# A change to a kernel

A Trainium2 kernel in Tile for eight cores. Each change is traced through the code before it is run; then its result is given, and at the end why.

## The inputs

From the reference program:

~~~python
kernel_name = 'mk_cond_resid_d4_seqx_r2_3bbf1d'
~~~

The reference program's inputs, by name, type and shape, before any split over the cores:

~~~text
x: bfloat16 [128, 128, 2048]
cond_128: bfloat16 [128, 128]
fside_S_0: bfloat16 [128]
L0_cond_weight: bfloat16 [128, 32, 9]
L0_cond_c_weight: bfloat16 [128, 128]
L1_cond_W0: bfloat16 [128, 128]
L1_cond_b0: bfloat16 [128]
L1_cond_W1: bfloat16 [128, 128]
L1_cond_b1: bfloat16 [128]
L1_cond_W2: bfloat16 [128, 8]
L1_cond_b2: bfloat16 [8]
L1_cond_weight: bfloat16 [8, 128, 128, 1]
L1_cond_bias_k: bfloat16 [8, 128]
L2_cond_weight: bfloat16 [128, 32, 9]
L2_cond_c_weight: bfloat16 [128, 128]
L3_cond_W0: bfloat16 [128, 128]
L3_cond_b0: bfloat16 [128]
L3_cond_W1: bfloat16 [128, 128]
L3_cond_b1: bfloat16 [128]
L3_cond_W2: bfloat16 [128, 8]
L3_cond_b2: bfloat16 [8]
L3_cond_weight: bfloat16 [8, 128, 128, 1]
L3_cond_bias_k: bfloat16 [8, 128]
~~~

## The kernel

This version passes the check below.

~~~python
from contextlib import ExitStack
import ml_dtypes
import numpy as np
import concourse.bass as bass
import concourse.tile as tile
from concourse import mybir
from concourse.kernels.custom_comms.operand import get_peer_info
from concourse.libnrt import PhysicalAddress, logical_to_physical_core_id
BF = mybir.dt.bfloat16
F32 = mybir.dt.float32
ACT = mybir.ActivationFunctionType
ALU = mybir.AluOpType
AX = mybir.AxisListType
ENG = mybir.EngineType
R = 8
W = R - 1
ARRIVAL = (0, 1, 3, 4, 2, 5, 6)
C = 128
L = 2048
T = 9
H = 4
SEG = 512
ALL_STEPS = 4
STEPS = 18
TWICE = ALL_STEPS + W * STEPS - 128
SPARE = W - 2
NRX = 4
NX = 3
HALVES = (((0, 1032), (1032, 1016)), ((0, 1024), (1024, 1024)))
def input_shard_spec():
    return {}
def _constants():
    ident = np.eye(128, dtype=np.float32)
    p = np.arange(128)
    rep = (p[:, None] % 32 == p[None, :] % 32).astype(np.float32)
    quad = (p[:, None] // 32 == np.arange(4)[None, :]).astype(np.float32)
    return np.concatenate([ident, rep, quad], axis=1).astype(ml_dtypes.bfloat16)
def _core(rank_logical):
    return PhysicalAddress.from_phys(logical_to_physical_core_id(rank_logical))
def kernel(tc, ins, outs):
    with ExitStack() as es:
        es.enter_context(tc.manual_schedule(engines={ENG.PE, ENG.Activation, ENG.DVE, ENG.SP, ENG.Pool}))
        _kernel(tc, es, ins, outs)
def _kernel(tc, es, ins, outs):
    nc = tc.nc
    out = outs[0]
    x = ins["x"]
    groups = [list(range(R))]
    pid = nc.sync.partition_id()
    first = nc.s_assert_within(
        STEPS * pid - (STEPS - ALL_STEPS) * ((pid + W) // R) - TWICE * (pid // W), 0, 128 - STEPS,
        skip_runtime_bounds_check_because="partition_id is in range(8)",
    )
    const = es.enter_context(tc.sbuf_pool(name="const", bufs=1))
    work = es.enter_context(tc.sbuf_pool(name="work", bufs=2))
    zpool = es.enter_context(tc.sbuf_pool(name="z", bufs=3))
    psum = es.enter_context(tc.psum_pool(name="psum", bufs=1))
    rx = [const.tile([128, W, L], BF, name=f"rx{i}") for i in range(NRX)]
    xt = [const.tile([128, L + 2 * H], BF, name=f"x{i}") for i in range(NX)]
    x2t = [const.tile([128, L + 2 * H], BF, name=f"xm{i}") for i in range(2)]
    def bank(which, k):
        return psum.tile([128, 512], F32, name=f"ps{which}{k}")
    def banks(which):
        return [bank(which, k) for k in range(4)]
    def load(eng, name, shape, src):
        t = const.tile(shape, BF, name=name)
        eng.dma_start(out=t[:], in_=src)
        return t
    def load_x(s):
        def go():
            nc.sync.dma_start(
                out=xt[s % NX][:, H:H + L],
                in_=x[bass.ds(first + s, 1)].rearrange("b p l -> p (b l)"),
            )
        if s < ALL_STEPS:
            go()
        else:
            with tc.If(pid != 0):
                go()
    def sends(s):
        return [k for k in ARRIVAL if k != SPARE or s < STEPS - TWICE]
    def row(v):
        return v.rearrange("(a n) -> a n", a=1)
    layer = ("L1", "L3")
    convs = ("L0", "L2")
    wl, cw, wk, mlp = [None] * 2, [None] * 2, [None] * 2, {}
    def load_wl(eng, j):
        wl[j] = load(eng, f"wl{j}", [32, 4, 32 * T], ins[f"{convs[j]}_cond_weight"].rearrange("(g o) i t -> o g (i t)", g=4))
    def load_cw(eng, j):
        cw[j] = load(eng, f"cw{j}", [128, 128], ins[f"{convs[j]}_cond_c_weight"][:, :])
    def load_wk(eng, j):
        wk[j] = load(eng, f"wk{j}", [128, 8, 128], ins[f"{layer[j]}_cond_weight"].rearrange("k o i a -> o k (i a)"))
    def load_w(eng, nm, j):
        v = ins[f"{layer[j]}_cond_{nm}"]
        mlp[nm, j] = load(eng, f"{nm}_{j}", list(v.shape), v[:, :])
    def load_b(eng, nm, j):
        v = ins[f"{layer[j]}_cond_{nm}"]
        mlp[nm, j] = load(eng, f"{nm}_{j}", [1, v.shape[0]], row(v))
    for j in range(2):
        load_b(nc.gpsimd, "b0", j)
    fs = load(nc.gpsimd, "fs", [128, 1], ins["fside_S_0"].rearrange("(n a) -> n a", a=1))
    for j in range(2):
        load_b(nc.gpsimd, "b1", j)
    load_cw(nc.gpsimd, 0)
    for j in range(2):
        load_b(nc.gpsimd, "b2", j)
    for j in range(2):
        load_w(nc.gpsimd, "bias_k", j)
    cst = load(nc.scalar, "cst", [128, 260], nc.inline_tensor(_constants(), name="own_consts")[:, :])
    ident = cst[:, 0:128]
    rep = cst[:, 128:256]
    quad = cst[:, 256:260]
    load_wl(nc.scalar, 0)
    load_w(nc.scalar, "W0", 0)
    load_w(nc.scalar, "W1", 0)
    cond = const.tile([STEPS, C], BF, name="cond")
    nc.sync.dma_start(out=cond[:], in_=ins["cond_128"][bass.ds(first, STEPS), :])
    load_w(nc.sync, "W0", 1)
    load_w(nc.sync, "W1", 1)
    load_w(nc.sync, "W2", 0)
    load_w(nc.sync, "W2", 1)
    load_wk(nc.sync, 0)
    load_x(0)
    load_wl(nc.sync, 1)
    load_cw(nc.sync, 1)
    load_wk(nc.sync, 1)
    load_x(1)
    tiny = const.tile([1, STEPS], BF, name="tiny")
    warm = const.tile([128, 512], BF, name="warm")
    ones = const.tile([1, STEPS], BF, name="ones")
    nc.vector.memset(ones[:], 1.0)
    nc.vector.memset(warm[:], 0.0)
    nc.scalar.activation(tiny[:], ones[:], ACT.Gelu)
    for t in (*xt, *x2t):
        nc.vector.memset(t[:, 0:H], 0.0)
        nc.vector.memset(t[:, H + L:], 0.0)
    load_x(2)
    diag = const.tile([128, 4, 128], BF, name="diag")
    nc.vector.memset(diag[:], 0.0)
    for g in range(4):
        nc.vector.tensor_copy(diag[:, g, 32 * g:32 * g + 32], ident[:, 32 * g:32 * g + 32])
    wc = [const.tile([128, T, 32], BF, name=f"wc{j}") for j in range(2)]
    cwr = [const.tile([128, 4, 4, 32], BF, name=f"cwr{j}") for j in range(2)]
    cbias = [const.tile([128, 4, STEPS], F32, name=f"cb{j}") for j in range(2)]
    wt = [const.tile([128, 2, 512], BF, name=f"wt{j}") for j in range(2)]
    cT = const.tile([128, STEPS], BF, name="cT")
    arep = const.tile([STEPS, 16, 32], BF, name="arep")
    abc = const.tile([128, 4, STEPS], F32, name="abc")
    aT = const.tile([8, 2, STEPS], BF, name="aT")
    mbias = const.tile([128, 2, STEPS], F32, name="mbias")
    mm = nc.tensor.matmul
    def conv_weights(j, ps):
        v = wl[j][:].rearrange("o g (i t) -> o g i t", t=T)
        for t in range(T):
            o = ps[:, 32 * t:32 * t + 32]
            mm(o, v[:, :, :, t], ident[0:32, 0:32], start=True, stop=t != H)
            if t == H:
                mm(o, rep[0:32, :], ident[0:32, 0:32], start=False, stop=True)
    def conv_weights_out(j, ps):
        nc.vector.tensor_copy(wc[j][:].rearrange("p t o -> p (t o)"), ps)
    def ctx_weights(j, ps):
        mm(ps, cw[j][:], ident, start=True, stop=True)
    def ctx_weights_out(j, ps):
        if j:
            narrow = const.tile([128, 128], BF, name="narrow")
            nc.scalar.copy(narrow[:], ps)
            ps = narrow[:]
        dup = ps.rearrange("p (g o) -> p g o", g=4).unsqueeze(2).to_broadcast([128, 4, 4, 32])
        (nc.gpsimd if j else nc.vector).tensor_copy(cwr[j][:], dup)
    def conv_bias(j, ps, extra=None):
        for g in range(4):
            mm(ps[:, STEPS * g:STEPS * (g + 1)], cwr[j][:, g].rearrange("p c o -> p (c o)"), cT[:], start=True, stop=True)
        if extra:
            extra()
            nc.vector.tensor_copy(side[:], p1[:, 500:504])
        nc.vector.tensor_tensor(cbias[j][:], ps.rearrange("p (g s) -> p g s", g=4), side[:].unsqueeze(2).to_broadcast([128, 4, STEPS]), ALU.add)
    def mix_weights(j, ps):
        for h in range(2):
            for q in range(4):
                mm(ps[h][32 * q:32 * q + 32, :], rep[:, 32 * q:32 * q + 32], diag[:].rearrange("p g o -> p (g o)"),
                   start=True, stop=False, tile_position=(0, 32 * q))
            for g in range(4):
                for q in range(4):
                    mm(ps[h][32 * q:32 * q + 32, 128 * g:128 * g + 128], wk[j][:, 4 * h + q, 32 * g:32 * g + 32], ident,
                       start=False, stop=g == 3, tile_position=(0, 32 * q))
    def mix_weights_out(j, ps):
        nc.vector.tensor_copy(wt[j][:, 0], ps[0][:])
        nc.scalar.copy(wt[j][:, 1], ps[1][:])
    acc, y, m, x2 = {}, {}, {}, {}
    def span(j, half):
        return (0, L) if half is None else HALVES[j][half]
    def taps(s, j, w, lo=0, hi=T, half=None):
        if lo == 0:
            acc[s, j, half] = banks(w)
        src = x2[s] if j else xt[s % NX]
        ps = acc[s, j, half]
        at, n = span(j, half)
        n //= 4
        for t in range(lo, hi):
            for g in range(4):
                for c in range(4):
                    mm(
                        ps[g][32 * c:32 * c + 32, 0:n],
                        wc[j][32 * g:32 * g + 32, t],
                        src[32 * g:32 * g + 32, at + n * c + t:at + n * c + t + n],
                        start=t == 0, stop=t == T - 1, tile_position=(32 * g, 32 * c),
                    )
    def conv_out(s, j, gs=range(4), half=None):
        ps = acc[s, j, half]
        n = span(j, half)[1] // 4
        if gs[0] == 0:
            y[s, j, half] = work.tile([128, 4, SEG], BF, name=f"y{j}")
        for g in gs:
            b = cbias[j][:, g, s:s + 1]
            o = y[s, j, half][:, g, 0:n]
            if g % 2:
                nc.scalar.activation(o, ps[g][:, 0:n], ACT.Identity, bias=b)
            else:
                nc.vector.tensor_scalar_add(o, ps[g][:, 0:n], b)
    def select(s, j):
        sel = work.tile([128, 2, 128], BF, name=f"sel{j}")
        for h in range(2):
            nc.vector.tensor_scalar(sel[:, h], rep, abc[:, 2 * j + h, s:s + 1], None, ALU.mult)
        return sel
    def aggregate(s, j, ps, sel=None, after=None, dve=False):
        sel = sel or select(s, j)
        for h in range(2):
            mm(ps, sel[:, h], wt[j][:, h], start=h == 0, stop=h == 1)
        if after:
            after()
        m[s, j] = mt = work.tile([128, 4, 128], BF, name=f"m{j}")
        mt = mt[:].rearrange("p g o -> p (g o)")
        if dve:
            nc.vector.tensor_copy(mt, ps)
        else:
            nc.scalar.copy(mt, ps)
    def conv(s, j, w):
        taps(s, j, w, 0, 6)
        aggregate(s, j, bank(w ^ 1, 0)[:])
        taps(s, j, w, 6, T)
        conv_out(s, j)
        if j == 0 and s + NX < STEPS:
            load_x(s + NX)
    def mix(s, j, w, half=None, parts=1):
        at, n = span(j, half)
        n //= 4
        if j:
            if half != 1 or parts == 2:
                outz[s] = zpool.tile([128, L], BF, name="z")
            dst = outz[s]
        else:
            x2[s] = x2t[s % 2]
            dst = x2[s][:, H:H + L]
        yy, mt = y.pop((s, j, half)), m[s, j]
        ps = banks(w)
        for g in range(4):
            for c in range(4):
                mm(
                    ps[c][:, 0:n], mt[32 * c:32 * c + 32, g], yy[32 * c:32 * c + 32, g, 0:n],
                    start=g == 0, stop=g == 3, tile_position=(32 * c, 0),
                )
        b = mbias[:, j, s:s + 1]
        for c in range(4):
            o = dst[:, at + n * c:at + n * c + n]
            if c % 2:
                nc.scalar.activation(o, ps[c][:, 0:n], ACT.Identity, bias=b)
            else:
                nc.vector.tensor_scalar_add(o, ps[c][:, 0:n], b)
        if j and parts == 2:
            emit(s, outz[s], half)
        elif j and half != 0:
            emit(s, outz[s])
    outz = {}
    cc = es.enter_context(tc.collective(replica_groups=groups, shared_outs=[b[:] for b in rx], sems=W * (NRX + 1) + NRX // 2))
    def credit(s):
        return cc.sems[W * (NRX + 1) + s % NRX // 2]
    def emit(s, z, half=None):
        at, n = span(1, half)
        b = rx[s % NRX]
        u = NRX if half else s % NRX
        slots = cc.sems[W * u:W * (u + 1)]
        for arm in tc.SwitchCoreId([ENG.Pool], n=128):
            r = arm.logical % R
            if r == 0:
                if s == 0 and not half:
                    cc.wait_entry_barrier(synchronizes=[])
                if 0 < s <= STEPS - NRX and s % 2 == 0:
                    old = [(s - 2) % NRX, (s - 1) % NRX]
                    for k in sends(s + NRX - 2):
                        p = get_peer_info(arm.pa, _core(arm.logical + 1 + k))
                        lanes = [1 << i for i in range(16) if p.peer_dma_mask >> i & 1]
                        cc.remote_sem_update(credit(s - 2), pid=p.peer_pid, routing_id=p.peer_routing_id,
                                             dma_engine_mask=lanes[(W * (s // 2) + k) % len(lanes)], release=[rx[o][:, k] for o in old])
                for k in sends(s):
                    lanes = get_peer_info(_core(arm.logical + 1 + k), arm.pa).peer_dma_mask.bit_count()
                    cc.wait_inc(slots[k], lanes, acquire=[b[:, k, at:at + n]])
            elif r - 1 in sends(s):
                if s >= NRX and s % 2 == 0:
                    cc.wait_inc(credit(s), 1, block_collective=True)
                p = get_peer_info(arm.pa, _core(arm.logical - r))
                cc.remote_dma(b[:, r - 1, at:at + n], z[:, at:at + n], remote_sem=slots[r - 1], pid=p.peer_pid,
                              routing_id=p.peer_routing_id, dma_engine_mask=p.peer_dma_mask)
        with tc.If(pid == 0):
            if s < ALL_STEPS:
                nc.sync.dma_start(out=out[s, :, at:at + n], in_=z[:, at:at + n])
            for k in sends(s):
                nc.sync.dma_start(out=out[ALL_STEPS + STEPS * k - TWICE * (k == W - 1) + s, :, at:at + n], in_=b[:, k, at:at + n])
    p0, p1, *p23 = banks(1)
    at = 32 * T
    def area(n):
        nonlocal at
        at += n
        return p0[:, at - n:at]
    def busy(n):
        for k in range(n):
            mm(p23[0][:], warm[:, 0:128], warm[:], start=True, stop=True)
    busy(9)
    ps = area(STEPS)
    mm(ps, cond[:], ident[0:STEPS, 0:STEPS], start=True, stop=True)
    nc.vector.tensor_copy(cT[:], ps)
    def hidden(nm, bn, h):
        ps = area(2 * STEPS)
        new = const.tile([128, 2, STEPS], BF, name=f"h{nm}")
        for j in range(2):
            o = ps[:, STEPS * j:STEPS * (j + 1)]
            mm(o, mlp[nm, j][:], h[j], start=True, stop=False)
            mm(o, mlp[bn, j][:], ones[:], start=False, stop=True)
        nc.scalar.activation(new[:].rearrange("p j s -> p (j s)"), ps, ACT.Gelu)
        return [new[:, j] for j in range(2)]
    busy(1)
    h = hidden("W0", "b0", [cT[:], cT[:]])
    conv_weights(0, p1[:, 0:32 * T])
    ctx_weights(0, p1[:, 288:416])
    conv_weights_out(0, p1[:, 0:32 * T])
    ctx_weights_out(0, p1[:, 288:416])
    h = hidden("W1", "b1", h)
    nc.scalar.activation(tiny[:], h[1][0:1], ACT.Exp)
    busy(1)
    logits = area(16)[0:STEPS]
    for j in range(2):
        o = logits[:, 8 * j:8 * j + 8]
        mm(o, h[j], mlp["W2", j][:], start=True, stop=False)
        mm(o, ones[:], mlp["b2", j][:], start=False, stop=True)
    nmax = const.tile([STEPS, 2], F32, name="nmax")
    sums = const.tile([STEPS, 2], F32, name="sums")
    rs = const.tile([STEPS, 2], F32, name="rs")
    att = const.tile([STEPS, 2, 8], F32, name="att")
    nc.vector.tensor_reduce(nmax[:], logits.rearrange("s (j k) -> s j k", j=2), AX.X, ALU.max, negate=True)
    for j in range(2):
        nc.scalar.activation(att[:, j], logits[:, 8 * j:8 * j + 8], ACT.Exp, bias=nmax[:, j:j + 1], accum_out=sums[:, j:j + 1])
    fsq = const.tile([128, 4], BF, name="fsq")
    side = const.tile([128, 4], F32, name="side")
    nc.gpsimd.tensor_tensor(fsq[:], quad, fs[:].to_broadcast([128, 4]), ALU.mult)
    conv_bias(0, p1[:, 416:416 + 4 * STEPS], lambda: mm(p1[:, 500:504], rep, fsq[:], start=True, stop=True))
    mix_weights(0, p23)
    mix_weights_out(0, p23)
    spread = area(4 * STEPS)
    def replicate(j):
        nc.vector.tensor_scalar(arep[:, 8 * j:8 * j + 8], att[:, j].unsqueeze(2).to_broadcast([STEPS, 8, 32]), rs[:, j:j + 1], None, ALU.mult)
    def broadcast(j):
        lo, hi = 2 * STEPS * j, 2 * STEPS * (j + 1)
        for q in range(2 * j, 2 * j + 2):
            mm(spread[:, STEPS * q:STEPS * (q + 1)], arep[:, 4 * q:4 * q + 4].rearrange("s k i -> s (k i)"), ident[0:STEPS, 0:STEPS], start=True, stop=True)
        nc.vector.tensor_copy(abc[:].rearrange("p q s -> p (q s)")[:, lo:hi], spread[:, lo:hi])
    nc.vector.reciprocal(rs[:], sums[:])
    replicate(0)
    taps(0, 0, 0, 0, 6, half=0)
    broadcast(0)
    sel = select(0, 0)
    replicate(1)
    taps(0, 0, 0, 6, T, half=0)
    conv_out(0, 0, half=0)
    ps = area(2 * STEPS)
    for j in range(2):
        mm(ps[0:8, STEPS * j:STEPS * (j + 1)], arep[:, 8 * j:8 * j + 8, 0], ident[0:STEPS, 0:STEPS], start=True, stop=True)
    nc.vector.tensor_copy(aT[:].rearrange("k j s -> k (j s)"), ps[0:8])
    aggregate(0, 0, p23[0][:], sel)
    conv_weights(1, p1[:, 0:32 * T])
    ctx_weights(1, p1[:, 288:416])
    ps = p0[:, 0:2 * STEPS]
    for j in range(2):
        mm(ps[:, STEPS * j:STEPS * (j + 1)], mlp["bias_k", j][:], aT[:, j], start=True, stop=True)
    nc.vector.tensor_copy(mbias[:].rearrange("p j s -> p (j s)"), ps)
    ctx_weights_out(1, p1[:, 288:416])
    conv_weights_out(1, p1[:, 0:32 * T])
    mix(0, 0, 0, half=0)
    broadcast(1)
    mix_weights(1, p23)
    conv_bias(1, p0[:, 64:64 + 4 * STEPS])
    mix_weights_out(1, p23)
    sel = select(0, 1)
    taps(0, 1, 0, 0, 6, half=0)
    aggregate(0, 1, p1[:], sel)
    taps(0, 1, 0, 6, T, half=0)
    conv_out(0, 1, half=0)
    sel = select(1, 0)
    taps(0, 0, 1, half=1)
    load_x(3)
    conv_out(0, 0, (0, 1), half=1)
    mix(0, 1, 0, half=0, parts=2)
    conv_out(0, 0, (2, 3), half=1)
    aggregate(1, 0, bank(0, 0)[:], sel)
    mix(0, 0, 1, half=1)
    taps(1, 0, 0, half=0)
    taps(0, 1, 1, half=1)
    conv_out(1, 0, half=0)
    mix(1, 0, 0, half=0)
    conv_out(0, 1, half=1)
    mix(0, 1, 1, half=1, parts=2)
    sel = select(1, 1)
    taps(1, 0, 0, half=1)
    load_x(4)
    conv_out(1, 0, half=1)
    taps(1, 1, 1, half=0)
    mix(1, 0, 0, half=1)
    conv_out(1, 1, half=0)
    aggregate(1, 1, bank(1, 0)[:], sel)
    taps(1, 1, 0, half=1)
    mix(1, 1, 1, half=0)
    conv_out(1, 1, half=1)
    mix(1, 1, 0, half=1)
    conv(2, 0, 1)
    mix(2, 0, 1)
    conv(2, 1, 1)
    conv(3, 0, 0)
    mix(2, 1, 1)
    mix(3, 0, 0)
    for s in range(4, STEPS):
        conv(s, 0, 0)
        conv(s - 1, 1, 1)
        mix(s, 0, 0)
        mix(s - 1, 1, 1)
    conv(STEPS - 1, 1, 0)
    mix(STEPS - 1, 1, 1)
~~~

## The check

Each version is built for the chip and then run in the instruction-level simulator with its race detector on. The run must end, and the outputs must be finite and agree with the reference within bounds. A version can fail by a data race, a semaphore race, a deadlock, NaN or inf, wrong values, a read of memory that it has not written, or a refusal by the build. The simulator fills memory that was never written with NaN and refuses most reads of bytes that still belong to an earlier tile. Tile gives a tile its slot at its first write; tiles of one tag take their slots in the order in which the code first writes them, while other ready work may be reordered; a deadlock over slots is found when the kernel is built.

## Change 1, to the kernel above

~~~diff
--- before.py
+++ after.py
@@ -30,11 +30,10 @@
 def input_shard_spec():
     return {}
 def _constants():
-    ident = np.eye(128, dtype=np.float32)
-    p = np.arange(128)
-    rep = (p[:, None] % 32 == p[None, :] % 32).astype(np.float32)
-    quad = (p[:, None] // 32 == np.arange(4)[None, :]).astype(np.float32)
-    return np.concatenate([ident, rep, quad], axis=1).astype(ml_dtypes.bfloat16)
+    p = np.arange(128)[:, None]
+    q = np.arange(128)[None, :]
+    cols = [p == q, p % 32 == q % 32, p % 64 == q % 64, p // 64 == np.arange(2), p // 32 % 2 == np.arange(2)]
+    return np.concatenate([c.astype(np.float32) for c in cols], axis=1).astype(ml_dtypes.bfloat16)
 def _core(rank_logical):
     return PhysicalAddress.from_phys(logical_to_physical_core_id(rank_logical))
 def kernel(tc, ins, outs):
@@ -96,23 +95,21 @@
     def load_b(eng, nm, j):
         v = ins[f"{layer[j]}_cond_{nm}"]
         mlp[nm, j] = load(eng, f"{nm}_{j}", [1, v.shape[0]], row(v))
-    for j in range(2):
-        load_b(nc.gpsimd, "b0", j)
+    for nm in ("b0", "b1", "b2"):
+        for j in range(2):
+            load_b(nc.gpsimd, nm, j)
     fs = load(nc.gpsimd, "fs", [128, 1], ins["fside_S_0"].rearrange("(n a) -> n a", a=1))
     for j in range(2):
-        load_b(nc.gpsimd, "b1", j)
-    load_cw(nc.gpsimd, 0)
-    for j in range(2):
-        load_b(nc.gpsimd, "b2", j)
-    for j in range(2):
         load_w(nc.gpsimd, "bias_k", j)
-    cst = load(nc.scalar, "cst", [128, 260], nc.inline_tensor(_constants(), name="own_consts")[:, :])
+    cst = load(nc.scalar, "cst", [128, 388], nc.inline_tensor(_constants(), name="own_consts")[:, :])
     ident = cst[:, 0:128]
     rep = cst[:, 128:256]
-    quad = cst[:, 256:260]
+    rep64 = cst[:, 256:384]
+    pair = cst[:, 384:386]
     load_wl(nc.scalar, 0)
     load_w(nc.scalar, "W0", 0)
     load_w(nc.scalar, "W1", 0)
+    load_cw(nc.scalar, 0)
     cond = const.tile([STEPS, C], BF, name="cond")
     nc.sync.dma_start(out=cond[:], in_=ins["cond_128"][bass.ds(first, STEPS), :])
     load_w(nc.sync, "W0", 1)
@@ -135,13 +132,15 @@
         nc.vector.memset(t[:, 0:H], 0.0)
         nc.vector.memset(t[:, H + L:], 0.0)
     load_x(2)
+    gm = const.tile([128, 2], F32, name="gm")
+    nc.vector.tensor_copy(gm[:], cst[:, 386:388])
     diag = const.tile([128, 4, 128], BF, name="diag")
     nc.vector.memset(diag[:], 0.0)
     for g in range(4):
         nc.vector.tensor_copy(diag[:, g, 32 * g:32 * g + 32], ident[:, 32 * g:32 * g + 32])
-    wc = [const.tile([128, T, 32], BF, name=f"wc{j}") for j in range(2)]
-    cwr = [const.tile([128, 4, 4, 32], BF, name=f"cwr{j}") for j in range(2)]
-    cbias = [const.tile([128, 4, STEPS], F32, name=f"cb{j}") for j in range(2)]
+    wc = [const.tile([128, T, 64], BF, name=f"wc{j}") for j in range(2)]
+    cwr = [const.tile([128, 2, 2, 64], BF, name=f"cwr{j}") for j in range(2)]
+    cbias = [const.tile([128, 2, STEPS], F32, name=f"cb{j}") for j in range(2)]
     wt = [const.tile([128, 2, 512], BF, name=f"wt{j}") for j in range(2)]
     cT = const.tile([128, STEPS], BF, name="cT")
     arep = const.tile([STEPS, 16, 32], BF, name="arep")
@@ -157,7 +156,9 @@
             if t == H:
                 mm(o, rep[0:32, :], ident[0:32, 0:32], start=False, stop=True)
     def conv_weights_out(j, ps):
-        nc.vector.tensor_copy(wc[j][:].rearrange("p t o -> p (t o)"), ps)
+        v = ps.rearrange("p (t o) -> p t o", t=T)
+        for g in range(2):
+            nc.vector.tensor_scalar(wc[j][:, :, 32 * g:32 * g + 32], v, gm[:, g:g + 1], None, ALU.mult)
     def ctx_weights(j, ps):
         mm(ps, cw[j][:], ident, start=True, stop=True)
     def ctx_weights_out(j, ps):
@@ -165,24 +166,20 @@
             narrow = const.tile([128, 128], BF, name="narrow")
             nc.scalar.copy(narrow[:], ps)
             ps = narrow[:]
-        dup = ps.rearrange("p (g o) -> p g o", g=4).unsqueeze(2).to_broadcast([128, 4, 4, 32])
+        dup = ps.rearrange("p (r o) -> p r o", r=2).unsqueeze(2).to_broadcast([128, 2, 2, 64])
         (nc.gpsimd if j else nc.vector).tensor_copy(cwr[j][:], dup)
     def conv_bias(j, ps, extra=None):
-        for g in range(4):
-            mm(ps[:, STEPS * g:STEPS * (g + 1)], cwr[j][:, g].rearrange("p c o -> p (c o)"), cT[:], start=True, stop=True)
+        for r in range(2):
+            mm(ps[:, STEPS * r:STEPS * (r + 1)], cwr[j][:, r].rearrange("p c o -> p (c o)"), cT[:], start=True, stop=True)
         if extra:
             extra()
-            nc.vector.tensor_copy(side[:], p1[:, 500:504])
-        nc.vector.tensor_tensor(cbias[j][:], ps.rearrange("p (g s) -> p g s", g=4), side[:].unsqueeze(2).to_broadcast([128, 4, STEPS]), ALU.add)
+            nc.vector.tensor_copy(side[:], p1[:, 500:502])
+        nc.vector.tensor_tensor(cbias[j][:], ps.rearrange("p (r s) -> p r s", r=2), side[:].unsqueeze(2).to_broadcast([128, 2, STEPS]), ALU.add)
     def mix_weights(j, ps):
         for h in range(2):
-            for q in range(4):
-                mm(ps[h][32 * q:32 * q + 32, :], rep[:, 32 * q:32 * q + 32], diag[:].rearrange("p g o -> p (g o)"),
-                   start=True, stop=False, tile_position=(0, 32 * q))
+            mm(ps[h][:], rep, diag[:].rearrange("p g o -> p (g o)"), start=True, stop=False)
             for g in range(4):
-                for q in range(4):
-                    mm(ps[h][32 * q:32 * q + 32, 128 * g:128 * g + 128], wk[j][:, 4 * h + q, 32 * g:32 * g + 32], ident,
-                       start=False, stop=g == 3, tile_position=(0, 32 * q))
+                mm(ps[h][:, 128 * g:128 * g + 128], wk[j][:, 4 * h:4 * h + 4, 32 * g:32 * g + 32], ident, start=False, stop=g == 3)
     def mix_weights_out(j, ps):
         nc.vector.tensor_copy(wt[j][:, 0], ps[0][:])
         nc.scalar.copy(wt[j][:, 1], ps[1][:])
@@ -197,43 +194,42 @@
         at, n = span(j, half)
         n //= 4
         for t in range(lo, hi):
-            for g in range(4):
-                for c in range(4):
-                    mm(
-                        ps[g][32 * c:32 * c + 32, 0:n],
-                        wc[j][32 * g:32 * g + 32, t],
-                        src[32 * g:32 * g + 32, at + n * c + t:at + n * c + t + n],
-                        start=t == 0, stop=t == T - 1, tile_position=(32 * g, 32 * c),
-                    )
+            for b in range(2):
+                for r in range(2):
+                    for c in range(2):
+                        col = at + n * (2 * b + c) + t
+                        mm(
+                            ps[2 * r + b][64 * c:64 * c + 64, 0:n],
+                            wc[j][64 * r:64 * r + 64, t],
+                            src[64 * r:64 * r + 64, col:col + n],
+                            start=t == 0, stop=t == T - 1, tile_position=(64 * r, 64 * c),
+                        )
     def conv_out(s, j, gs=range(4), half=None):
         ps = acc[s, j, half]
         n = span(j, half)[1] // 4
         if gs[0] == 0:
             y[s, j, half] = work.tile([128, 4, SEG], BF, name=f"y{j}")
         for g in gs:
-            b = cbias[j][:, g, s:s + 1]
+            b = cbias[j][:, g // 2, s:s + 1]
             o = y[s, j, half][:, g, 0:n]
             if g % 2:
                 nc.scalar.activation(o, ps[g][:, 0:n], ACT.Identity, bias=b)
             else:
                 nc.vector.tensor_scalar_add(o, ps[g][:, 0:n], b)
     def select(s, j):
-        sel = work.tile([128, 2, 128], BF, name=f"sel{j}")
+        sel = work.tile([128, 2, 32], BF, name=f"sel{j}")
         for h in range(2):
-            nc.vector.tensor_scalar(sel[:, h], rep, abc[:, 2 * j + h, s:s + 1], None, ALU.mult)
+            nc.vector.tensor_scalar(sel[:, h], rep[:, 0:32], abc[:, 2 * j + h, s:s + 1], None, ALU.mult)
         return sel
-    def aggregate(s, j, ps, sel=None, after=None, dve=False):
+    def aggregate(s, j, ps, sel=None):
         sel = sel or select(s, j)
+        ps = ps[:, 0:256]
         for h in range(2):
-            mm(ps, sel[:, h], wt[j][:, h], start=h == 0, stop=h == 1)
-        if after:
-            after()
-        m[s, j] = mt = work.tile([128, 4, 128], BF, name=f"m{j}")
-        mt = mt[:].rearrange("p g o -> p (g o)")
-        if dve:
-            nc.vector.tensor_copy(mt, ps)
-        else:
-            nc.scalar.copy(mt, ps)
+            v = wt[j][:, h].rearrange("p (r g o) -> p r g o", r=2, g=2)
+            for q in range(4):
+                mm(ps[32 * q:32 * q + 32, :], sel[:, h], v[:, :, q % 2], start=h == 0, stop=h == 1, tile_position=(0, 32 * q))
+        m[s, j] = mt = work.tile([128, 2, 128], BF, name=f"m{j}")
+        nc.scalar.copy(mt[:].rearrange("p r o -> p (r o)"), ps)
     def conv(s, j, w):
         taps(s, j, w, 0, 6)
         aggregate(s, j, bank(w ^ 1, 0)[:])
@@ -253,12 +249,13 @@
             dst = x2[s][:, H:H + L]
         yy, mt = y.pop((s, j, half)), m[s, j]
         ps = banks(w)
-        for g in range(4):
-            for c in range(4):
-                mm(
-                    ps[c][:, 0:n], mt[32 * c:32 * c + 32, g], yy[32 * c:32 * c + 32, g, 0:n],
-                    start=g == 0, stop=g == 3, tile_position=(32 * c, 0),
-                )
+        for b in range(2):
+            for r in range(2):
+                for c in range(2):
+                    mm(
+                        ps[2 * b + c][:, 0:n], mt[64 * c:64 * c + 64, r], yy[64 * c:64 * c + 64, 2 * r + b, 0:n],
+                        start=r == 0, stop=r == 1, tile_position=(64 * c, 0),
+                    )
         b = mbias[:, j, s:s + 1]
         for c in range(4):
             o = dst[:, at + n * c:at + n * c + n]
@@ -348,10 +345,10 @@
     nc.vector.tensor_reduce(nmax[:], logits.rearrange("s (j k) -> s j k", j=2), AX.X, ALU.max, negate=True)
     for j in range(2):
         nc.scalar.activation(att[:, j], logits[:, 8 * j:8 * j + 8], ACT.Exp, bias=nmax[:, j:j + 1], accum_out=sums[:, j:j + 1])
-    fsq = const.tile([128, 4], BF, name="fsq")
-    side = const.tile([128, 4], F32, name="side")
-    nc.gpsimd.tensor_tensor(fsq[:], quad, fs[:].to_broadcast([128, 4]), ALU.mult)
-    conv_bias(0, p1[:, 416:416 + 4 * STEPS], lambda: mm(p1[:, 500:504], rep, fsq[:], start=True, stop=True))
+    fsq = const.tile([128, 2], BF, name="fsq")
+    side = const.tile([128, 2], F32, name="side")
+    nc.gpsimd.tensor_tensor(fsq[:], pair, fs[:].to_broadcast([128, 2]), ALU.mult)
+    conv_bias(0, p1[:, 416:416 + 2 * STEPS], lambda: mm(p1[:, 500:502], rep64, fsq[:], start=True, stop=True))
     mix_weights(0, p23)
     mix_weights_out(0, p23)
     spread = area(4 * STEPS)
@@ -386,7 +383,7 @@
     mix(0, 0, 0, half=0)
     broadcast(1)
     mix_weights(1, p23)
-    conv_bias(1, p0[:, 64:64 + 4 * STEPS])
+    conv_bias(1, p0[:, 64:64 + 2 * STEPS])
     mix_weights_out(1, p23)
     sel = select(0, 1)
     taps(0, 1, 0, 0, 6, half=0)
~~~

### Trace

1. The hunks in order.
 - `_constants` becomes five column blocks of widths 128, 128, 128, 2 and 2.
 - Loads: the Pool bias loads are reordered, `cst` becomes `[128, 388]`, `quad` goes, `rep64` and `pair` come, and `load_cw(…, 0)` moves to the ACT queue.
 - New F32 tile `gm`, from `cst[:, 386:388]`.
 - `wc` becomes `[128, T, 64]`, `cwr` `[128, 2, 2, 64]`, `cbias` `[128, 2, STEPS]`.
 - `conv_weights_out` is two masked `tensor_scalar`; `ctx_weights_out` and `conv_bias` go from 4 groups to 2 pairs.
 - `mix_weights` uses full 128-column matmuls.
 - `taps` uses 64×64 tiles into bank `2 * r + b`.
 - `conv_out` indexes the bias by `g // 2`; `sel` shrinks to 32 columns.
 - `aggregate` writes four column tiles of 256 columns; `m` becomes `[128, 2, 128]`.
 - `mix` uses 64-row tiles into bank `2 * b + c`.
 - `fsq` and `side` become two columns wide, and the `conv_bias` areas shrink to 36 columns.
 No semaphore, collective, `rx` or output DMA line is touched.

2. Constants. Widths sum to 388, matching `[128, 388]`. `ident` is 0:128, `rep` 128:256, `rep64` 256:384, `pair` 384:386, mask 386:388. `p // 32 % 2` parses as `(p // 32) % 2`, so `gm[p, g]` is 1 when p's 32-block is the g-th of its pair. `p // 64 == np.arange(2)` broadcasts to `[128, 2]`. No remaining line reads `quad`.

3. Loads. `cw[0]` is first read by `ctx_weights(0, …)`, long after the ACT-queue DMA is issued; Tile supplies the wait. The ACT queue has no earlier wait that depends on `cw[0]`. `fs` is read by the Pool multiply into `fsq`, SBUF only, so no PSUM operand lands on Pool. Closed.

4. Conv weights. `conv_weights` leaves `ps[(g i), 32t + o]`. The new lines `nc.vector.tensor_scalar(wc[j][:, :, 32 * g:32 * g + 32], v, gm[:, g:g + 1], None, ALU.mult)` read 288 PSUM columns as `[128, 9, 32]` and write `[128, 9, 32]` for g = 0, 1. Together these fill all 64 columns. Row p = 32 has `gm` = (0, 1), so columns 0:32 are zero and 32:64 hold its weights: a block-diagonal 64×64 for each pair. The scalar is `[128, 1]` F32 and only one tensor input is in PSUM, which is legal. `gm` is written on DVE, well before.

5. Context bias. `ps.rearrange("p (r o) -> p r o", r=2)` splits 128 outputs into 2×64, and the copy repeats each over c. Matmul r then gives output partition 64c + o the bias of channel 64r + o. `rep64` with `fsq` gives `fs[64r + m % 64]` at column 500 + r. The areas are 416:452 and 500:502 in `p1`, and 64:100 in `p0`; the first is clear of 288:416 and the last is clear of 0:36 and of `area`, which starts at 288. The `to_broadcast([128, 2, STEPS])` shape matches `cbias`. Each start clears only written-bits of finished groups, not data.

6. `mix_weights`. The old columns `rep[:, 32q:32q+32]`, taken for q = 0..3, are exactly the columns of `rep`, so one matmul with M = 128 gives the same seed. Then `wk[j][:, 4 * h:4 * h + 4, 32 * g:32 * g + 32]` is a stationary operand of 4×32 = 128 columns in order (q, i); `conv_weights` likewise feeds an unflattened 4×32 stationary operand. It accumulates into columns 128g:128g+128, all of which the seed matmul wrote with start. The group in the bank is single, so no second start clears its bits.

7. `taps`, first trip t = 0: order (b, r, c) gives banks 0, 0, 2, 2, 1, 1, 3, 3, with row tile 64r and column tile 64c. Can two row tiles write one bank at once? The Trainium skill's PSUM page warns that different row tiles may not share a bank at the same time, whereas column tiles may. Bank `2 * r + b` fixes r per bank: 0 and 1 take row 0, 2 and 3 take row 64. The next tap repeats that. Each (bank, c) pair gets its own start at t = 0 over its two quadrants and a stop at t = 8. Middle trip t = 4, b = 1, c = 1: `col` = at + 3n + 4, ending at + 4n + 4, inside L + 8. Last trip t = 8: at + 3n + 8 + n = 2056 for a whole step, exactly the width of `xt`. With halves of `HALVES`, n is 258, 254 or 256; all below 512. Closed.

8. `conv_out`. Bank g = 2r + b holds channel 64r + o at partition 64c + o for segment 2b + c. The bias index `g // 2` is r, as step 5 laid out. All of `y[:, g, 0:n]` is written for g = 0..3, including the split calls (0, 1) and (2, 3), both before `mix(0, 0, 1, half=1)`.

9. `aggregate`. `mix` will need `mt[64c + 32e + i, r, o]` equal to the mixed weight for input 64r + 32e + i. `wt` columns are (g_old, o) with g_old = 2r + e, so `"p (r g o) -> p r g o"` is the right split, and `v[:, :, q % 2]` picks e for q = 2c + e. `sel[:, h]` is `rep[:, 0:32]` scaled by `abc`, summing over the four k of half h. Output is `ps[32q:32q+32, 0:256]`, tile (0, 32q), K = 128. For h = 0 each quadrant is started; for h = 1 each accumulates. Four starts in one bank touch four different quadrants, so the bits of none are lost. ACT then copies 256 columns, all written, into `[128, 2, 128]`.

10. Suspicion: is the moving operand `v[:, :, q % 2]`, shape `[128, 2, 128]` with step 256 between runs, accepted against a `[32, 256]` output? An operand is one start address with step/count pairs and the element counts agree (256). SBUF page of the Trainium skill: later dims are element steps along the partition; that is a legal pattern. Whether the builder compares shapes rather than counts is not printed; the stationary side shows unflattened operands are taken. This stays as residual doubt, not a fault.

11. `mix`. For (b, r, c): bank `2 * b + c`, row tile 64c, so c is fixed per bank and row tiles never share one. r = 0 starts and r = 1 stops. `yy[64c:64c+64, 2 * r + b]` holds channels 64r.. of segment 2b + c, matched by `mt[64c:64c+64, r]`. The bank index equals the segment, and the output loop places bank c at `at + n * c`. Values agree with the old scheme.

12. Bank reuse between phases. `taps` writes bank 1 with row tile 0, while `mix` writes bank 1 with row tile 64. Between the two come evictions on ACT or DVE under a new tile of the same tag, so semaphores separate them. In `conv` the 128-row `aggregate` uses `bank(w ^ 1, 0)`, a different tile from the open accumulators. First writes now go 0, 2, 1, 3 over separate tags, and every release waits on reads issued earlier in program order, so no cycle arises.

13. Callers. No call passes `after` or `dve`. Per partition, `wc` grows by 1152 bytes in total and `cst` by 256; `cwr` gives back 1024, `m` 2048 and `sel` 1536. Space falls.

14. Weighing. Layout, bias, masks, row-tile banks and start flags all agree. The riskiest new access is the row-tiled write `ps[2 * r + b][64 * c:64 * c + 64, 0:n]`, closed by the bank index holding r. The only residue is the builder's view of the strided moving operand. The forecast is a pass.

Verdict before the run: it passes the check (chance of passing: 88 in 100).

### Result

The version was refused by the build.

~~~text
AssertionError: matmul: the stationary operand (lhsT) lowers to [[1024, 128], [128, 4], [1, 32]], which must be a [K, M] pattern with exactly one free dimension (got 3 dims including the partition dim); slice or rearrange lhsT so its free dims merge (the compiler back end: "RHS AP can only have one free dimension")
~~~

## Trying a fix

The message prints a stationary operand of pattern [[1024, 128], [128, 4], [1, 32]]. The step 1024 is one row of `wk[j]`, a `[128, 8, 128]` tile. Slicing `4 * h:4 * h + 4` gives 4 runs spaced 128 apart, and `32 * g:32 * g + 32` gives 32 adjacent elements. Merging needs a step of 32 between runs, but it is 128. So the single matmul that the change put into `mix_weights` has two free dimensions. Step 6 cleared it by `conv_weights`, where the steps are 288 and 9: 32 × 9 = 288, so those dimensions merge. The repair must give each stationary operand one free dimension. Four matmuls per g, one per q, do so without a new DMA layout. The full-width seed can stay. The other stationary operands in the change have one free dimension.

~~~diff
--- before.py
+++ after.py
@@ -180,5 +180,7 @@
             mm(ps[h][:], rep, diag[:].rearrange("p g o -> p (g o)"), start=True, stop=False)
             for g in range(4):
-                mm(ps[h][:, 128 * g:128 * g + 128], wk[j][:, 4 * h:4 * h + 4, 32 * g:32 * g + 32], ident, start=False, stop=g == 3)
+                for q in range(4):
+                    mm(ps[h][32 * q:32 * q + 32, 128 * g:128 * g + 128], wk[j][:, 4 * h + q, 32 * g:32 * g + 32], ident,
+                       start=False, stop=g == 3, tile_position=(0, 32 * q))
     def mix_weights_out(j, ps):
         nc.vector.tensor_copy(wt[j][:, 0], ps[0][:])
~~~

Each stationary slice is now 32 adjacent columns. The seed sets the written-bits of all 512 columns in all four quadrants, and the column tiles add to them in queue order without another start, so the values match the old scheme. No space is added. The remaining risk is a fault that this refusal hid: `aggregate` feeds `v[:, :, q % 2]`, with two free dimensions, against a flat 256-column output. A moving operand may have them, but a shape comparison could object. Chance of passing: 80 in 100.

The patched version passed the check.

The run confirms that four matmuls per g, each with one run of 32 columns, are accepted and leave the values right; nothing was run on a chip. The patch cures the fault and adds no wait. It gives up the single 128-column accumulation per g and keeps the full-width seed. The operand `v[:, :, q % 2]`, which the forecast doubted, passed as well. The printed code shows no other place to mend.

## Why change 1 failed

The rule that decides the case is the builder's own: the free dims of the stationary operand must merge into one. It comes from the message of the refused build. Before the change, `wk[j][:, 4 * h + q, 32 * g:32 * g + 32]` met it, because the integer index drops the block dim.

On a chip. The build refuses this version, so no program exists and nothing reaches a chip.

The trace in hindsight. Step 6 went wrong. It took `conv_weights` as a precedent for "a stationary operand of 4×32 = 128 columns" without testing whether the dims of each merge. The printed shapes `[32, 4, 32 * T]` and `[128, 8, 128]` were enough to do both sums before the run.

Step 10 then leaned on that error: "the stationary side shows unflattened operands are taken". It put its doubt on the moving operand `v[:, :, q % 2]`, which the patched version keeps and which passed. Step 14's "only residue" was therefore on the wrong operand.

To carry over. When a change replaces several matmuls by one with a sliced multi-dim lhsT, multiply each inner free count by its step and compare with the next step; the free dims must merge into one. A precedent counts only after the same sum is done for it.
